# A change to a kernel

A Trainium2 kernel in raw Bass. Each change is traced through the code before it is run; then its result is given, and at the end why.

## The inputs

From the reference program:

~~~python
kernel_name = 'mk_conv_seq_d1_conv_nchw256_r2_e01132'
_drawn_inputs = setup_inputs
def setup_inputs(seed: int=0):
    np.random.seed(seed)
    _w = jnp.asarray
    def _rec_inputs():
        import jax
        import jax.numpy as jnp
        _gk = jax.random.key(seed)
        x = 7.22e-05 + 1 * jax.random.normal(jax.random.fold_in(_gk, 1), (8, 128, 32, 32), jnp.float32)
        return x
    x = _rec_inputs()
    def _L0_conv_setup():
        import jax, jax.numpy as jnp
        import numpy as np
        B, C, CI, H, W = (8, 128, 64, 32, 32)
        key = jax.random.key(seed)
        ks = jax.random.split(key, 8)
        s = 0.05
        return {'x': jax.random.normal(ks[0], (B, C, H, W), dtype=jnp.float32), 'Wq': jax.random.normal(ks[1], (CI, C), dtype=jnp.float32) * s, 'bq': jax.random.normal(ks[2], (CI,), dtype=jnp.float32) * s, 'Wk': jax.random.normal(ks[3], (CI, C), dtype=jnp.float32) * s, 'bk': jax.random.normal(ks[4], (CI,), dtype=jnp.float32) * s, 'Wv': jax.random.normal(ks[5], (C, C), dtype=jnp.float32) * s, 'bv': jax.random.normal(ks[6], (C,), dtype=jnp.float32) * s, 'gamma': jnp.zeros((1,), dtype=jnp.float32) + 0.5}
    _L0_conv_all = _L0_conv_setup()
    _L0_conv_in = {k: v for k, v in _L0_conv_all.items() if k in ('Wq', 'bq', 'Wk', 'bk', 'Wv', 'bv', 'gamma')}
    del _L0_conv_all
    return {'x': x, 'L0_conv_Wq': _L0_conv_in['Wq'], 'L0_conv_bq': _L0_conv_in['bq'], 'L0_conv_Wk': _L0_conv_in['Wk'], 'L0_conv_bk': _L0_conv_in['bk'], 'L0_conv_Wv': _L0_conv_in['Wv'], 'L0_conv_bv': _L0_conv_in['bv'], 'L0_conv_gamma': _L0_conv_in['gamma']}
def setup_inputs(seed=0):
    import zlib
    import numpy as np
    out = dict(_drawn_inputs(seed))
    spreads = {}
    factors = {'L0_conv_bq': 4.162, 'L0_conv_bk': 8.0}
    for name, (base, spread) in spreads.items():
        noise = np.random.default_rng([zlib.crc32(name.encode()), seed]).standard_normal(out[name].shape)
        drawn = base * np.exp(spread * noise) if base else spread * noise
        out[name] = jnp.asarray(drawn.astype(out[name].dtype))
    for name, factor in factors.items():
        out[name] = (out[name] * factor).astype(out[name].dtype)
    return out
~~~

## The kernel

This version passes the check below.

~~~python
from contextlib import ExitStack
import concourse.bass as bass
import concourse.mybir as mybir
BATCHES = 8
CHANNELS = 128
HEAD = 64
PIXELS = 32 * 32
TILE = 128
CHUNK = 512
HALVES = PIXELS // CHUNK
TILES = PIXELS // TILE
CHUNK_TILES = CHUNK // TILE
STEPS = HALVES * TILES
ALL_STEPS = BATCHES * STEPS
CHUNKS = BATCHES * HALVES
MAXES = 2 * CHUNK_TILES
VCOLS = 2 * CHANNELS + 2
PAIR = 2
PART = PAIR * TILE
PARTS = CHUNKS * CHUNK_TILES // PAIR
PART_STEPS = ALL_STEPS // PARTS
AHEAD = 2
LAG = 2
RING = 8
IMAGES = 4
TURNED = 3
IDENTITY_MADE = 2
SETUP_MADE = 14
WARM_UP = 10
FIRST = ["k0", "q0", "k1", "q1"]
DVE_LOW = 2
SPREAD_MX, SPREAD_REST = 4, 2
EARLY = 18
EARLY_MAXES = {0: (1, 1, 1), 1: (1, 2, 1), 2: (1, 3, 1), 3: (1, 4, 1), 4: (1, 5, 1), 5: (1, 6, 2),
               6: (2, 0, 1), 7: (2, 1, 2), 8: (2, 3, 1), 9: (2, 4, 2), 10: (2, 6, 2),
               11: (3, 0, 1), 12: (3, 1, 1), 13: (3, 2, 2), 14: (3, 4, 1), 15: (3, 5, 1), 16: (3, 6, 1), 17: (3, 7, 1)}
MAX_TURNS = {0: ("mt", 0, 1), 4: ("mt", 1, 0), 8: ("mt", 1, 1)}
QK_STEPS, FIRST_QK_STEPS = (7, 11), (10, 13)
V_STEPS, FIRST_V_STEPS = (3, 15), (7, 15)
X_HI_STEPS, X_LO_STEPS = (4, 8), (5, 9)
def max_jobs(s):
    if s < EARLY:
        c, first, count = EARLY_MAXES[s]
        return [(c, i) for i in range(first, first + count)]
    chunk = (s + 14) // TILES
    return [(chunk, (s + 14) % TILES)] if chunk < CHUNKS else []
def side_jobs(s):
    b, k = divmod(s, STEPS)
    jobs = []
    if s in MAX_TURNS:
        jobs.append(MAX_TURNS[s])
    qk_steps, v_steps = (FIRST_QK_STEPS, FIRST_V_STEPS) if b == 0 else (QK_STEPS, V_STEPS)
    if k in qk_steps and b + 2 < BATCHES:
        jobs.append(("qk", b + 2, qk_steps.index(k)))
    if k in v_steps and b + 1 < BATCHES:
        jobs.append(("v", b + 1, v_steps.index(k)))
    return jobs
FIRST_MAXES = [("mx", 1, 0)]
WORK_ORDER = FIRST_MAXES + [job for s in range(ALL_STEPS)
                            for job in [("mx", c, i) for c, i in max_jobs(s)] + side_jobs(s)]
PLACE = {job: n for n, job in enumerate(WORK_ORDER)}
def bank_of(job):
    return (PLACE[job] + 1) % 2
def job_before(job):
    n = PLACE[job] - 2
    return WORK_ORDER[n] if n >= 0 else None
def low_on_dve(s):
    return s >= PART_STEPS and s % PART_STEPS == DVE_LOW
def low_count(s):
    return sum(low_on_dve(i) == low_on_dve(s) for i in range(s + 1))
FIRST_ORDER = [(0, 0), (1, 0), (0, 1), (1, 1), (2, 0), (3, 0), (2, 1), (3, 1)]
def first_bank(t, h):
    return t if t < PAIR and h == 0 else t - PAIR if h == 0 else PAIR + t % PAIR
def finish_step(part):
    return PART_STEPS * part + PART_STEPS + AHEAD
def max_count(chunk, i):
    return MAXES * chunk + i + 1
def max_place(i):
    return i // HALVES, i % HALVES
def turn_count(c, half):
    return HALVES * c + half + 1
def half_count(n, h):
    return HALVES * (n - 1) + h + 1
def loads(n, each=1):
    return 16 * each * ((n + 1) // 2 if n % 2 else n // 2)
def wait(engine, semaphore, count):
    if count > 0:
        engine.wait_ge(semaphore, count)
def attention_program(nc, x, x_turned, w_turned, biases, bv, gamma, out):
    fp32 = mybir.dt.float32
    fp32r = mybir.dt.float32r
    bf16 = mybir.dt.bfloat16
    ALU = mybir.AluOpType
    ACT = mybir.ActivationFunctionType
    AX = mybir.AxisListType
    x_dram = x.rearrange("b c h w -> b c (h w)")
    with ExitStack() as ctx:
        def sbuf(name, shape, dtype):
            return ctx.enter_context(nc.sbuf_tensor(name, shape, dtype))
        def psum(name, shape, dtype):
            return ctx.enter_context(nc.psum_tensor(name, shape, dtype))
        def sem(name):
            return ctx.enter_context(nc.semaphore(name))
        identity = sbuf("identity", [128, 128], fp32)
        identity_r = sbuf("identity_r", [128, 128], fp32r)
        w_v_plain = sbuf("w_v_plain", [CHANNELS, CHANNELS], fp32)
        w_qk_t = sbuf("w_qk_t", [CHANNELS, 2 * HEAD], fp32)
        w_qk_hi = sbuf("w_qk_hi", [CHANNELS, 2 * HEAD], fp32r)
        w_qk_lo = sbuf("w_qk_lo", [CHANNELS, 2 * HEAD], fp32r)
        w_v_t = sbuf("w_v_t", [CHANNELS, CHANNELS], fp32)
        w_kk_t = sbuf("w_kk_t", [CHANNELS, 2 * HEAD], fp32)
        w_qq_t = sbuf("w_qq_t", [CHANNELS, 2 * HEAD], fp32)
        all_biases = sbuf("all_biases", [2 * HEAD, 3], fp32)
        b_kk, b_qq, b_qk = (all_biases[:, i:i + 1] for i in range(3))
        exp_of_identity = sbuf("exp_of_identity", [128, 1], fp32)
        b_v = sbuf("b_v", [128, CHANNELS], fp32)
        gamma_col = sbuf("gamma_col", [128, 1], fp32)
        gamma_bv = sbuf("gamma_bv", [128, CHANNELS], fp32)
        x_sb = sbuf("x_sb", [CHANNELS, IMAGES, PIXELS], fp32)
        x_turned_sb = sbuf("x_turned_sb", [TILE, TURNED, TILES, CHANNELS], fp32)
        x_hi = sbuf("x_hi", [CHANNELS, PIXELS], fp32r)
        x_lo = sbuf("x_lo", [CHANNELS, PIXELS], fp32r)
        q_first = sbuf("q_first", [HEAD, CHUNK], fp32)
        v_first = sbuf("v_first", [TILE, CHUNK_TILES, CHANNELS], fp32)
        qk_hi = sbuf("qk_hi", [2 * HEAD, PIXELS], fp32r)
        qk_lo = sbuf("qk_lo", [2 * HEAD, PIXELS], fp32r)
        q_hihi = [sbuf(f"q_hihi{p}", [128, PIXELS], fp32r) for p in range(2)]
        k_hilo = [sbuf(f"k_hilo{p}", [128, PIXELS], fp32r) for p in range(2)]
        q_lomax = [sbuf(f"q_lomax{p}", [128, PIXELS], fp32r) for p in range(2)]
        k_hione = [sbuf(f"k_hione{p}", [128, PIXELS], fp32r) for p in range(2)]
        values = [sbuf(f"values{p}", [TILE, TILES, VCOLS], fp32r) for p in range(2)]
        values_b = [sbuf(f"values_b{p}", [TILE, TILES, CHANNELS + 2], bf16) for p in range(2)]
        neg_max = sbuf("neg_max", [TILE, TILES, 2], fp32)
        neg_max_r = sbuf("neg_max_r", [TILE, TILES], fp32r)
        weight = sbuf("weight", [TILE, RING, CHUNK], fp32)
        weight_hi = sbuf("weight_hi", [TILE, RING, CHUNK], fp32r)
        weight_lo = sbuf("weight_lo", [TILE, RING, CHUNK], bf16)
        low_sum = sbuf("low_sum", [TILE, 2, PAIR, CHANNELS], fp32)
        one_over = sbuf("one_over", [TILE, 2, PAIR], fp32)
        with_x = sbuf("with_x", [TILE, PAIR, CHANNELS], fp32)
        y_sb = sbuf("y_sb", [TILE, HALVES, CHUNK_TILES, CHANNELS], fp32)
        scores = psum("scores", [TILE, 2, CHUNK], fp32)
        sums = psum("sums", [TILE, CHUNK_TILES, CHUNK], fp32)
        work = psum("work", [128, 2 * CHUNK], fp32)
        w_kk_loaded = sem("w_kk_loaded")
        w_qq_loaded = sem("w_qq_loaded")
        w_qk_loaded = sem("w_qk_loaded")
        biases_loaded = sem("biases_loaded")
        rest_loaded = sem("rest_loaded")
        first_x_loaded = [sem(f"first_x_loaded{h}") for h in range(HALVES)]
        x_loaded = [sem(f"x_loaded{i}") for i in range(IMAGES)]
        x_turned_loaded = [sem(f"x_turned_loaded{i}") for i in range(TURNED)]
        spread_mx = [sem(f"spread_mx{p}") for p in range(2)]
        spread_first = [sem(f"spread_first{h}") for h in range(HALVES)]
        spread_rest = [sem(f"spread_rest{p}") for p in range(2)]
        last_stored = sem("last_stored")
        y_stored = [sem(f"y_stored{h}") for h in range(HALVES)]
        pool_setup = sem("pool_setup")
        first_q_lo_done = sem("first_q_lo_done")
        w_split = sem("w_split")
        x_lo_done = sem("x_lo_done")
        first_v_lo_done = sem("first_v_lo_done")
        values_b_done = sem("values_b_done")
        weight_lo_pool_done = sem("weight_lo_pool_done")
        with_bias_done = sem("with_bias_done")
        first_done = sem("first_done")
        qk_done = sem("qk_done")
        v_done = sem("v_done")
        mx_done = sem("mx_done")
        mt_done = sem("mt_done")
        scores_done = sem("scores_done")
        hi_step = sem("hi_step")
        sums_done = sem("sums_done")
        first_hi_done = sem("first_hi_done")
        first_ones_done = sem("first_ones_done")
        first_q_done = sem("first_q_done")
        first_v_done = sem("first_v_done")
        w_v_ready = sem("w_v_ready")
        x_hi_done = sem("x_hi_done")
        qk_hi_done = sem("qk_hi_done")
        v_hi_done = sem("v_hi_done")
        weight_hi_done = sem("weight_hi_done")
        low_sum_done = sem("low_sum_done")
        max_rows_done = sem("max_rows_done")
        max_row_sent = [sem(f"max_row_sent{p}") for p in range(2)]
        first_lo_done = sem("first_lo_done")
        qk_lo_done = sem("qk_lo_done")
        v_lo_done = sem("v_lo_done")
        neg_max_done = sem("neg_max_done")
        neg_max_r_done = sem("neg_max_r_done")
        weight_lo_done = sem("weight_lo_done")
        first_v_rest_done = sem("first_v_rest_done")
        first_q_rest_done = sem("first_q_rest_done")
        total_done = sem("total_done")
        one_over_done = sem("one_over_done")
        y_done = sem("y_done")
        with_x_done = sem("with_x_done")
        block = ctx.enter_context(nc.Block())
        def bank(i):
            return work[:, i * CHUNK:(i + 1) * CHUNK]
        def chunk(h):
            return slice(h * CHUNK, (h + 1) * CHUNK)
        def tile(t):
            return slice(t * TILE, (t + 1) * TILE)
        def part_tile(kt, it):
            return slice(kt * PART + it * TILE, kt * PART + (it + 1) * TILE)
        def part_banks(u):
            return slice(u % 2 * PAIR, (u % 2 + 1) * PAIR)
        def key_tile(s, kt):
            return s % PART_STEPS * PAIR + kt
        def quarter(half):
            return slice(half * CHUNK_TILES, (half + 1) * CHUNK_TILES)
        def image(n):
            return x_sb[:, n % IMAGES]
        def by_tiles(place):
            return place.rearrange("p (t c) -> p t c", c=CHANNELS)
        def wait_x(engine, n):
            if n > 0:
                engine.wait_ge(x_loaded[n % IMAGES], 16 * (n // IMAGES + (n % IMAGES > 0)))
            else:
                for h in range(HALVES):
                    engine.wait_ge(first_x_loaded[h], 16)
        def wait_spread_mx(engine, n):
            if n > 1:
                engine.wait_ge(spread_mx[n % 2], 16 * SPREAD_MX * (n // 2))
            else:
                for h in range(HALVES):
                    engine.wait_ge(spread_first[h], 16 * SPREAD_MX)
        def wait_max_row(engine, c, half=1):
            if c < HALVES:
                engine.wait_ge(max_rows_done, turn_count(c, half))
            else:
                engine.wait_ge(max_row_sent[c % 2], 16 * CHUNK_TILES * (c // 2))
        def wait_low(engine, s):
            engine.wait_ge(weight_lo_done if low_on_dve(s) else weight_lo_pool_done, low_count(s))
        def wait_lo_summed(engine, s):
            if s >= 0:
                engine.wait_ge(sums_done, s // PART_STEPS + 1)
        def store_last(engine, it):
            engine.wait_ge(y_done, PAIR * (PARTS - 1) + it + 1)
            at = PAIR + it
            engine.dma_start(out[BATCHES - 1][:, CHUNK_TILES + at], y_sb[:, 1, at]).then_inc(last_stored, 16)
        @block.sync
        def _(sp):
            def load_x(n):
                sp.dma_start(image(n), x_dram[n]).then_inc(x_loaded[n % IMAGES], 16)
            def load_x_turned(n):
                wait(sp, y_done, CHUNK_TILES * HALVES * (n - TURNED + 1))
                sp.dma_start(x_turned_sb[:, n % TURNED], x_turned[n]).then_inc(x_turned_loaded[n % TURNED], 16)
            def spread(n):
                p = n % 2
                sp.wait_ge(qk_hi_done, half_count(n, HALVES - 1))
                wait(sp, scores_done, STEPS * (n - 1))
                sp.dma_start(k_hilo[p][0:HEAD, :].bitcast(fp32), qk_hi[HEAD:2 * HEAD, :].bitcast(fp32)).then_inc(spread_mx[p], 16)
                sp.dma_start(q_hihi[p][0:HEAD, :].bitcast(fp32), qk_hi[0:HEAD, :].bitcast(fp32)).then_inc(spread_mx[p], 16)
                sp.dma_start(q_hihi[p][HEAD:2 * HEAD, :].bitcast(fp32), qk_hi[0:HEAD, :].bitcast(fp32)).then_inc(spread_mx[p], 16)
                sp.wait_ge(qk_lo_done, half_count(n, HALVES - 1))
                sp.dma_start(k_hilo[p][HEAD:2 * HEAD, :].bitcast(fp32), qk_lo[HEAD:2 * HEAD, :].bitcast(fp32)).then_inc(spread_mx[p], 16)
                sp.dma_start(q_lomax[p][0:HEAD, :].bitcast(fp32), qk_lo[0:HEAD, :].bitcast(fp32)).then_inc(spread_rest[p], 16)
                sp.dma_start(k_hione[p][0:HEAD, :].bitcast(fp32), qk_hi[HEAD:2 * HEAD, :].bitcast(fp32)).then_inc(spread_rest[p], 16)
            def spread_by_halves():
                for h in range(HALVES):
                    cols = chunk(h)
                    sp.wait_ge(qk_hi_done, half_count(1, h))
                    sp.dma_start(k_hilo[1][0:HEAD, cols].bitcast(fp32), qk_hi[HEAD:2 * HEAD, cols].bitcast(fp32)).then_inc(spread_first[h], 16)
                    sp.dma_start(q_hihi[1][0:HEAD, cols].bitcast(fp32), qk_hi[0:HEAD, cols].bitcast(fp32)).then_inc(spread_first[h], 16)
                    sp.dma_start(q_hihi[1][HEAD:2 * HEAD, cols].bitcast(fp32), qk_hi[0:HEAD, cols].bitcast(fp32)).then_inc(spread_first[h], 16)
                    sp.wait_ge(qk_lo_done, half_count(1, h))
                    sp.dma_start(k_hilo[1][HEAD:2 * HEAD, cols].bitcast(fp32), qk_lo[HEAD:2 * HEAD, cols].bitcast(fp32)).then_inc(spread_first[h], 16)
                sp.dma_start(q_lomax[1][0:HEAD, :].bitcast(fp32), qk_lo[0:HEAD, :].bitcast(fp32)).then_inc(spread_rest[1], 16)
                sp.dma_start(k_hione[1][0:HEAD, :].bitcast(fp32), qk_hi[HEAD:2 * HEAD, :].bitcast(fp32)).then_inc(spread_rest[1], 16)
            def send_max_row(c):
                n, h = divmod(c, HALVES)
                sp.wait_ge(neg_max_r_done, HALVES * HALVES + c - 1)
                wait(sp, scores_done, STEPS * (n - 2) + TILES * (h + 1))
                for t in range(CHUNK_TILES):
                    at = h * CHUNK_TILES + t
                    row = q_lomax[n % 2][HEAD:HEAD + 1, tile(at)].bitcast(fp32)
                    sp.dma_start(row.rearrange("a (i b) -> a i b", b=1),
                                 neg_max_r[:, at:at + 1].bitcast(fp32)).then_inc(max_row_sent[c % 2], 16)
            def store_y(c):
                sp.wait_ge(y_done, CHUNK_TILES * (c + 1))
                sp.dma_start(out[c // HALVES][:, quarter(c % HALVES)], y_sb[:, c % HALVES]).then_inc(y_stored[c % HALVES], 16)
            sp.dma_start(x_sb[:, 0, chunk(0)], x_dram[0][:, chunk(0)]).then_inc(first_x_loaded[0], 16)
            sp.dma_start(all_biases[:, :], biases).then_inc(biases_loaded, 16)
            sp.dma_start(x_sb[:, 0, chunk(1)], x_dram[0][:, chunk(1)]).then_inc(first_x_loaded[1], 16)
            sp.dma_start(w_v_plain[:, :], w_turned[3]).then_inc(rest_loaded, 16)
            sp.dma_start(w_qk_t[:, :], w_turned[2]).then_inc(w_qk_loaded, 16)
            sp.dma_start(b_v[:, :], bv.rearrange("(a c) -> a c", a=1).broadcast_to([128, CHANNELS])).then_inc(rest_loaded, 16)
            sp.dma_start(gamma_col[:, :], gamma.rearrange("(p a) -> p a", a=1).broadcast_to([128, 1])).then_inc(rest_loaded, 16)
            load_x(1)
            for h in range(HALVES):
                sp.wait_ge(first_hi_done, FIRST.index(f"k{h}") + 1)
                sp.dma_start(k_hione[0][0:HEAD, chunk(h)].bitcast(fp32), k_hilo[0][0:HEAD, chunk(h)].bitcast(fp32)).then_inc(first_ones_done, 16)
            for n in range(2, IMAGES):
                load_x(n)
            load_x_turned(0)
            spread_by_halves()
            load_x_turned(1)
            for b in range(BATCHES):
                if b > 0:
                    send_max_row(2 * b + 1)
                    store_y(2 * b - 1)
                    if b + IMAGES - 1 < BATCHES:
                        load_x(b + IMAGES - 1)
                    if b + 1 < BATCHES:
                        load_x_turned(b + 1)
                if b + 1 < BATCHES:
                    send_max_row(2 * b + 2)
                if b + 2 < BATCHES:
                    spread(b + 2)
                store_y(2 * b)
            sp.wait_ge(y_done, PAIR * (PARTS - 1))
            sp.dma_start(out[BATCHES - 1][:, CHUNK_TILES:CHUNK_TILES + PAIR], y_sb[:, 1, 0:PAIR]).then_inc(last_stored, 16)
            store_last(sp, 0)
            sp.wait_ge(y_stored[0], 16 * BATCHES)
            sp.wait_ge(y_stored[1], 16 * (BATCHES - 1))
            sp.wait_ge(last_stored, 16 * (1 + PAIR))
        @block.gpsimd
        def _(pool):
            pool.memset(identity[:, :], 0.0).then_inc(pool_setup, 1)
            pool.wait_ge(pool_setup, 1)
            pool.affine_select(out=identity[:, :], in_=identity[:, :], compare_op=ALU.not_equal, fill=1.0,
                               base=0, pattern=[[-1, 128]], channel_multiplier=1).then_inc(pool_setup, 1)
            pool.wait_ge(pool_setup, IDENTITY_MADE)
            pool.tensor_scalar(identity_r[:, :], identity[:, :], 0.0, 1.0, ALU.add, ALU.mult).then_inc(pool_setup, 1)
            made = IDENTITY_MADE + 1
            for p in range(2):
                pool.wait_ge(pool_setup, made)
                pool.memset(values[p][:, :, 2 * CHANNELS:VCOLS].bitcast(fp32), 1.0).then_inc(pool_setup, 1)
                pool.memset(values_b[p][:, :, CHANNELS:CHANNELS + 2], 1.0).then_inc(pool_setup, 1)
                pool.wait_ge(pool_setup, made + 2)
                pool.memset(q_lomax[p][HEAD:128, :].bitcast(fp32), 0.0).then_inc(pool_setup, 1)
                pool.memset(k_hione[p][HEAD:128, :].bitcast(fp32), 0.0).then_inc(pool_setup, 1)
                pool.wait_ge(pool_setup, made + 4)
                pool.memset(k_hione[p][HEAD:HEAD + 1, :].bitcast(fp32), 1.0).then_inc(pool_setup, 1)
                made += 5
            pool.wait_ge(first_q_done, 1)
            pool.tensor_tensor(q_lomax[0][0:HEAD, chunk(0)], q_first[:, :], q_hihi[0][0:HEAD, chunk(0)],
                               ALU.subtract).then_inc(first_q_lo_done, 1)
            pool.wait_ge(pool_setup, made)
            pool.wait_ge(rest_loaded, 3 * 16)
            pool.tensor_scalar(gamma_bv[:, :], b_v[:, :], gamma_col[:, :], 1.0, ALU.mult, ALU.mult).then_inc(pool_setup, 1)
            pool.wait_ge(pool_setup, SETUP_MADE)
            def rest_of_x(n, h):
                pool.wait_ge(x_hi_done, half_count(n - 1, h))
                if n > 2:
                    pool.wait_ge(qk_done, half_count(n - 1, h))
                pool.tensor_tensor(x_lo[:, chunk(h)], image(n)[:, chunk(h)], x_hi[:, chunk(h)],
                                   ALU.subtract).then_inc(x_lo_done, 1)
            def first_v_rest():
                pool.wait_ge(first_v_done, 1)
                pool.wait_ge(v_hi_done, 1)
                pool.tensor_tensor(values[0][:, quarter(0), 0:CHANNELS], v_first[:, :],
                                   values[0][:, quarter(0), CHANNELS:2 * CHANNELS], ALU.subtract).then_inc(first_v_lo_done, 1)
            def short_values(n, half):
                pool.wait_ge(v_hi_done, HALVES * n + half + 1)
                pool.tensor_scalar(values_b[n % 2][:, quarter(half), 0:CHANNELS],
                                   values[n % 2][:, quarter(half), CHANNELS:2 * CHANNELS].bitcast(fp32), 0.0, 1.0,
                                   ALU.add, ALU.mult).then_inc(values_b_done, 1)
            def low_weights(s):
                pool.wait_ge(weight_hi_done, s + 1)
                wait_lo_summed(pool, s - RING)
                r = s % RING
                pool.tensor_tensor(weight_lo[:, r], weight[:, r], weight_hi[:, r], ALU.subtract).then_inc(weight_lo_pool_done, 1)
            def add_bias(c):
                n, h = divmod(c, HALVES)
                pool.wait_ge(x_turned_loaded[n % TURNED], 16 * (n // TURNED + 1))
                place = x_turned_sb[:, n % TURNED, quarter(h)]
                bias = gamma_bv[:, :].rearrange("p (a c) -> p a c", a=1).broadcast_to([TILE, CHUNK_TILES, CHANNELS])
                pool.tensor_tensor(place, place, bias, ALU.add).then_inc(with_bias_done, 1)
            pool.wait_ge(w_qk_loaded, 16)
            pool.tensor_scalar(w_qk_hi[:, :], w_qk_t[:, :], 0.0, 1.0, ALU.add, ALU.mult).then_inc(w_split, 1)
            pool.wait_ge(w_split, 1)
            pool.tensor_tensor(w_qk_lo[:, :], w_qk_t[:, :], w_qk_hi[:, :], ALU.subtract).then_inc(w_split, 1)
            first_v_rest()
            short_values(0, 0)
            low_weights(0)
            for s in range(ALL_STEPS):
                b, k = divmod(s, STEPS)
                if s + 1 < ALL_STEPS and not low_on_dve(s + 1):
                    low_weights(s + 1)
                if s == 0:
                    short_values(0, 1)
                if k == 0 and b > 0:
                    short_values(b, 1)
                if k == (10 if b == 0 else 6) and b + 1 < BATCHES:
                    short_values(b + 1, 0)
                if s == 4:
                    add_bias(0)
                if k == (8 if b == 0 else 1):
                    add_bias(HALVES * b + 1)
                if k in X_LO_STEPS and b + 2 < BATCHES:
                    rest_of_x(b + 2, X_LO_STEPS.index(k))
                if k == 13 and b + 1 < BATCHES:
                    add_bias(HALVES * (b + 1))
        @block.tensor
        def _(pe):
            def wait_read_out(job):
                name, n, i = job
                if name == "mx":
                    pe.wait_ge(neg_max_done, max_count(n, i))
                elif name == "qk":
                    pe.wait_ge(qk_lo_done, half_count(n, i))
                elif name == "v":
                    pe.wait_ge(v_lo_done, half_count(n, i))
                elif name == "mt":
                    pe.wait_ge(max_rows_done, turn_count(n, i))
            def take_bank(job):
                held = job_before(job)
                if held is None:
                    pe.wait_ge(first_q_done if bank_of(job) == 1 else first_q_rest_done, 1)
                else:
                    wait_read_out(held)
                return bank(bank_of(job))
            def project_qk(n, h, place):
                if n == 1:
                    pe.wait_ge(w_qk_loaded, 16)
                    wait_x(pe, n)
                    last = pe.matmul(place, w_qk_t[:, :], image(n)[:, chunk(h)], start=True, stop=True)
                else:
                    pe.wait_ge(w_split, 2)
                    pe.wait_ge(x_lo_done, half_count(n - 1, h))
                    pe.matmul(place, w_qk_hi[:, :], x_hi[:, chunk(h)], start=True, stop=False)
                    pe.matmul(place, w_qk_lo[:, :], x_hi[:, chunk(h)], start=False, stop=False)
                    last = pe.matmul(place, w_qk_hi[:, :], x_lo[:, chunk(h)], start=False, stop=True)
                last.then_inc(qk_done, 1)
            def project_v(n, half, place):
                for t in range(CHUNK_TILES):
                    last = pe.matmul(place[:, tile(t)], image(n)[:, tile(half * CHUNK_TILES + t)], w_v_t[:, :],
                                     start=True, stop=True)
                last.then_inc(v_done, 1)
            def max_scores(n, t, h, place):
                p = n % 2
                pe.matmul(place, q_hihi[p][:, tile(t)], k_hilo[p][:, chunk(h)], start=True, stop=True).then_inc(mx_done, 1)
            def turn_max(c, tiles, place):
                for t in tiles:
                    at = (c % HALVES) * CHUNK_TILES + t
                    last = pe.transpose(place[0:1, tile(t)].bitcast(fp32r), neg_max_r[:, at:at + 1], identity_r[:, :])
                last.then_inc(mt_done, 1)
            def do_max(c, i):
                n, h = divmod(c, HALVES)
                if n == 1 and h == 0 and i < HALVES:
                    pe.wait_ge(spread_first[i], 16 * SPREAD_MX)
                elif n > 1 and h == 0 and i == 0:
                    wait_spread_mx(pe, n)
                tile_of, keys = max_place(i)
                max_scores(n, h * CHUNK_TILES + tile_of, keys, take_bank(("mx", c, i)))
            def do_job(job):
                name, n, i = job
                place = take_bank(job)
                if name == "qk":
                    project_qk(n, i, place)
                elif name == "v":
                    wait_x(pe, n)
                    project_v(n, i, place)
                elif name == "mt":
                    pe.wait_ge(neg_max_r_done, turn_count(n, i))
                    turn_max(n, range(i * PAIR, (i + 1) * PAIR), place)
            def score_tile(s):
                b, k = divmod(s, STEPS)
                h, half, p = k // TILES, k % TILES // PART_STEPS, b % 2
                if s % PART_STEPS == 0:
                    wait_max_row(pe, HALVES * b + h, half)
                if s == TILES:
                    pe.wait_ge(first_q_rest_done, 1)
                if k == 0 and b > 0:
                    pe.wait_ge(spread_rest[p], loads(b, SPREAD_REST))
                wait(pe, weight_hi_done, s - 1)
                at = h * CHUNK + half * PART
                queries = slice(at, at + PART)
                for kt in range(PAIR):
                    keys = tile(key_tile(s, kt))
                    place = scores[:, s % 2, kt * PART:(kt + 1) * PART]
                    pe.matmul(place, k_hilo[p][:, keys], q_hihi[p][:, queries], start=True, stop=False)
                    last = pe.matmul(place, k_hione[p][:, keys], q_lomax[p][:, queries], start=False, stop=True)
                last.then_inc(scores_done, 1)
            def sums_hi(s):
                b, k = divmod(s, STEPS)
                u, j, p, r = s // PART_STEPS, s % PART_STEPS, b % 2, s % RING
                if k in (0, 2):
                    if b > 0:
                        pe.wait_ge(v_lo_done, half_count(b, k // 2))
                    elif k == 0:
                        pe.wait_ge(first_v_lo_done, 1)
                    else:
                        pe.wait_ge(first_v_rest_done, 1)
                if j == 0:
                    wait(pe, y_done, PAIR * (u - 1))
                pe.wait_ge(weight_hi_done, s + 1)
                for kt in range(PAIR):
                    for it in range(PAIR):
                        last = pe.matmul(sums[:, u % 2 * PAIR + it, 0:VCOLS], weight_hi[:, r, part_tile(kt, it)],
                                         values[p][:, key_tile(s, kt)], start=(j == 0 and kt == 0), stop=False)
                last.then_inc(hi_step, 1)
            def sums_lo(s):
                b, p, u = s // STEPS, s // STEPS % 2, s // PART_STEPS
                steps = range(s - PART_STEPS + 1, s + 1)
                pe.wait_ge(values_b_done, HALVES * (b + 1))
                for i in steps:
                    wait_low(pe, i)
                for it in range(PAIR):
                    for i in steps:
                        for kt in range(PAIR):
                            last = pe.matmul(sums[:, u % 2 * PAIR + it, CHANNELS:VCOLS], weight_lo[:, i % RING, part_tile(kt, it)],
                                             values_b[p][:, key_tile(i, kt)], start=False, stop=(i == s and kt == 1))
                last.then_inc(sums_done, 1)
            def keep_busy(turns, place):
                for _ in range(turns):
                    pe.transpose(place[:, 0:128], identity[:, :], identity[:, :])
            pe.wait_ge(pool_setup, IDENTITY_MADE)
            keep_busy(WARM_UP, sums[:, 0])
            def project_first(name):
                h = int(name[1])
                place = scores[:, h] if name[0] == "k" else bank(1 - h)
                pe.wait_ge(first_x_loaded[h], 16)
                pe.matmul(place, (w_kk_t if name[0] == "k" else w_qq_t)[:, :],
                          x_sb[:, 0, chunk(h)], start=True, stop=True).then_inc(first_done, 1)
            for name in FIRST[:3]:
                pe.wait_ge(w_kk_loaded if name[0] == "k" else w_qq_loaded, 16)
                project_first(name)
            def first_max(n):
                t, h = FIRST_ORDER[n]
                if n >= CHUNK_TILES:
                    pe.wait_ge(neg_max_done, n - CHUNK_TILES + 1)
                max_scores(0, t, h, sums[:, first_bank(t, h)])
            pe.wait_ge(first_hi_done, FIRST.index("q0") + 1)
            pe.wait_ge(first_lo_done, 1)
            first_max(0)
            first_max(1)
            pe.wait_ge(first_lo_done, HALVES)
            first_max(2)
            first_max(3)
            pe.wait_ge(w_v_ready, 1)
            project_v(0, 0, scores[:, 0])
            first_max(4)
            first_max(5)
            first_max(6)
            pe.wait_ge(neg_max_r_done, 1)
            pe.wait_ge(pool_setup, SETUP_MADE)
            turn_max(0, range(PAIR), scores[:, 1])
            first_max(7)
            project_first(FIRST[3])
            pe.wait_ge(first_q_lo_done, 1)
            pe.wait_ge(first_ones_done, HALVES * 16)
            pe.wait_ge(first_v_done, 1)
            for s in range(AHEAD):
                score_tile(s)
            pe.wait_ge(neg_max_done, CHUNK_TILES + PAIR + 1)
            project_v(0, 1, sums[:, PAIR])
            pe.wait_ge(first_hi_done, len(FIRST))
            for name, c, i in FIRST_MAXES:
                do_max(c, i)
            for s in range(ALL_STEPS + LAG):
                if s + AHEAD < ALL_STEPS:
                    score_tile(s + AHEAD)
                if s < ALL_STEPS:
                    for c, i in max_jobs(s):
                        do_max(c, i)
                if s < PART_STEPS:
                    if s == 0:
                        pe.wait_ge(neg_max_done, CHUNK_TILES + PAIR)
                    sums_hi(s)
                elif PART_STEPS + LAG <= s < ALL_STEPS:
                    if s == PART_STEPS + LAG:
                        pe.wait_ge(qk_lo_done, HALVES)
                    sums_hi(s - LAG)
                if LAG <= s < ALL_STEPS and (s - LAG) % PART_STEPS == PART_STEPS - 1:
                    sums_lo(s - LAG)
                if s == 1:
                    pe.wait_ge(neg_max_done, MAXES)
                    project_qk(1, 0, sums[:, PAIR + 1])
                if s == 2:
                    pe.wait_ge(first_v_rest_done, 1)
                    project_qk(1, 1, sums[:, PAIR])
                if s < ALL_STEPS:
                    for job in side_jobs(s):
                        do_job(job)
            p, u = (BATCHES - 1) % 2, PARTS - 1
            pe.wait_ge(weight_hi_done, ALL_STEPS)
            for it in range(PAIR):
                place = sums[:, u % 2 * PAIR + it]
                for i in range(ALL_STEPS - LAG, ALL_STEPS):
                    for kt in range(PAIR):
                        pe.matmul(place[:, 0:VCOLS], weight_hi[:, i % RING, part_tile(kt, it)],
                                  values[p][:, key_tile(i, kt)], start=False, stop=False)
                for i in range(ALL_STEPS - PART_STEPS, ALL_STEPS):
                    if it == 0:
                        wait_low(pe, i)
                    for kt in range(PAIR):
                        last = pe.matmul(place[:, CHANNELS:VCOLS], weight_lo[:, i % RING, part_tile(kt, it)],
                                         values_b[p][:, key_tile(i, kt)], start=False, stop=(i == ALL_STEPS - 1 and kt == 1))
                last.then_inc(sums_done, 1)
        @block.scalar
        def _(act):
            act.dma_start(w_kk_t[:, :], w_turned[0]).then_inc(w_kk_loaded, 16)
            act.dma_start(w_qq_t[:, :], w_turned[1]).then_inc(w_qq_loaded, 16)
            act.wait_ge(pool_setup, IDENTITY_MADE)
            act.activation(exp_of_identity[:, :], identity[:, 0:1], ACT.Exp)
            def round_qk(n, h, place):
                act.wait_ge(qk_done, half_count(n, h))
                if h == 0 and n > 1:
                    act.wait_ge(spread_rest[(n - 1) % 2], loads(n - 1, SPREAD_REST))
                    wait_spread_mx(act, n - 1)
                act.activation(qk_hi[:, chunk(h)], place, ACT.Identity, bias=b_qk).then_inc(qk_hi_done, 1)
            def round_x(n, h):
                wait_x(act, n)
                if n > 2:
                    act.wait_ge(qk_done, half_count(n - 1, h))
                act.activation(x_hi[:, chunk(h)], image(n)[:, chunk(h)], ACT.Copy).then_inc(x_hi_done, 1)
            def round_v(n, half, place):
                act.wait_ge(v_done, HALVES * n + half + 1)
                act.activation(values[n % 2][:, quarter(half), CHANNELS:2 * CHANNELS], by_tiles(place),
                               ACT.Copy).then_inc(v_hi_done, 1)
            def write_max_rows(count, at, first, last, place):
                act.wait_ge(mt_done, count)
                act.activation(q_lomax[0][HEAD:HEAD + 1, at + first:at + last], place[0:1, first:last], ACT.Copy).then_inc(max_rows_done, 1)
            def do_job(job):
                name, n, i = job
                if name == "qk":
                    round_qk(n, i, bank(bank_of(job)))
                elif name == "v":
                    round_v(n, i, bank(bank_of(job)))
                elif name == "mt":
                    write_max_rows(turn_count(n, i), n * CHUNK, i * PART, (i + 1) * PART, bank(bank_of(job)))
            def exponentials(s):
                r = s % RING
                act.wait_ge(scores_done, s + 1)
                if s >= RING:
                    wait_low(act, s - RING)
                act.activation(weight[:, r], scores[:, s % 2], ACT.Exp)
                wait(act, hi_step, s - RING + 1)
                act.activation(weight_hi[:, r], scores[:, s % 2], ACT.Exp).then_inc(weight_hi_done, 1)
            def take_low_sum(u):
                act.wait_ge(sums_done, u + 1)
                wait(act, total_done, u - 1)
                act.activation(low_sum[:, u % 2], sums[:, part_banks(u), 0:CHANNELS], ACT.Copy).then_inc(low_sum_done, 1)
            act.wait_ge(biases_loaded, 16)
            def first_k(h):
                act.wait_ge(first_done, FIRST.index(f"k{h}") + 1)
                act.activation(k_hilo[0][:, chunk(h)], scores[:, h], ACT.Identity, bias=b_kk).then_inc(first_hi_done, 1)
            def first_q(h, place):
                act.wait_ge(first_done, FIRST.index(f"q{h}") + 1)
                act.activation(q_hihi[0][:, chunk(h)], place, ACT.Identity, bias=b_qq).then_inc(first_hi_done, 1)
            first_k(0)
            first_q(0, bank(1))
            first_k(1)
            act.activation(q_first[:, :], bank(1)[0:HEAD, :], ACT.Identity, bias=all_biases[0:HEAD, 1:2]).then_inc(first_q_done, 1)
            act.wait_ge(rest_loaded, 3 * 16)
            act.activation(w_v_t[:, :], w_v_plain[:, :], ACT.Copy, scale=gamma_col[:, :]).then_inc(w_v_ready, 1)
            round_v(0, 0, scores[:, 0])
            act.activation(v_first[:, :], by_tiles(scores[:, 0]), ACT.Copy).then_inc(first_v_done, 1)
            act.wait_ge(pool_setup, SETUP_MADE)
            write_max_rows(1, 0, 0, PART, scores[:, 1])
            exponentials(0)
            first_q(1, bank(0))
            round_v(0, 1, sums[:, PAIR])
            exponentials(1)
            for s in range(ALL_STEPS):
                b, k = divmod(s, STEPS)
                if s + AHEAD < ALL_STEPS:
                    exponentials(s + AHEAD)
                if s in (1, 2):
                    round_qk(1, s - 1, sums[:, PAIR + 2 - s])
                if s >= LAG and (s - LAG) % PART_STEPS == PART_STEPS - 1:
                    take_low_sum((s - LAG) // PART_STEPS)
                for job in side_jobs(s):
                    do_job(job)
                if k in X_HI_STEPS and b + 2 < BATCHES:
                    round_x(b + 2, X_HI_STEPS.index(k))
            store_last(act, 1)
        @block.vector
        def _(dve):
            def rest_of_qk(n, h, place):
                dve.wait_ge(qk_hi_done, half_count(n, h))
                dve.scalar_tensor_tensor(qk_lo[:, chunk(h)], place, b_qk, qk_hi[:, chunk(h)],
                                         ALU.add, ALU.subtract).then_inc(qk_lo_done, 1)
            def rest_of_v(n, half, place):
                dve.wait_ge(v_hi_done, HALVES * n + half + 1)
                dve.tensor_tensor(values[n % 2][:, quarter(half), 0:CHANNELS], by_tiles(place),
                                  values[n % 2][:, quarter(half), CHANNELS:2 * CHANNELS], ALU.subtract).then_inc(v_lo_done, 1)
            def maximum(t, h, place):
                dve.reduce_max(neg_max[:, t, h:h + 1], place, AX.X, negate=True).then_inc(neg_max_done, 1)
            def round_second(half):
                cols = slice(CHUNK_TILES + half * PAIR, CHUNK_TILES + (half + 1) * PAIR)
                dve.wait_ge(neg_max_done, MAXES + CHUNK_TILES * (half + 1))
                dve.tensor_reduce(neg_max_r[:, cols], neg_max[:, cols], AX.X, ALU.min).then_inc(neg_max_r_done, 1)
            def round_max(c):
                cols = quarter(c % HALVES)
                dve.wait_ge(neg_max_done, MAXES * (c + 1))
                if c < 2 * HALVES:
                    dve.wait_ge(mt_done, HALVES * (c - 1))
                else:
                    wait_max_row(dve, c - HALVES)
                dve.tensor_reduce(neg_max_r[:, cols], neg_max[:, cols], AX.X, ALU.min).then_inc(neg_max_r_done, 1)
            def do_max(c, i):
                n, h = divmod(c, HALVES)
                dve.wait_ge(mx_done, max_count(c, i))
                tile_of, keys = max_place(i)
                maximum(h * CHUNK_TILES + tile_of, keys, bank(bank_of(("mx", c, i))))
                if c == 1 and i % CHUNK_TILES == CHUNK_TILES - 1:
                    round_second(i // CHUNK_TILES)
                if c > 1 and i == MAXES - 1:
                    round_max(c)
            def do_job(job):
                name, n, i = job
                if name == "qk":
                    rest_of_qk(n, i, bank(bank_of(job)))
                elif name == "v":
                    rest_of_v(n, i, bank(bank_of(job)))
            def low_weights(s):
                r = s % RING
                dve.wait_ge(weight_hi_done, s + 1)
                wait_lo_summed(dve, s - RING)
                dve.tensor_tensor(weight_lo[:, r], weight[:, r], weight_hi[:, r], ALU.subtract).then_inc(weight_lo_done, 1)
            def add_low(u):
                dve.wait_ge(low_sum_done, u + 1)
                place = sums[:, part_banks(u), CHANNELS:2 * CHANNELS]
                dve.tensor_tensor(place, place, low_sum[:, u % 2], ALU.add).then_inc(total_done, 1)
            def invert(u):
                dve.wait_ge(low_sum_done, u + 1)
                wait(dve, y_done, PAIR * (u - 1))
                dve.reciprocal(one_over[:, u % 2], sums[:, part_banks(u), 2 * CHANNELS]).then_inc(one_over_done, 1)
            def finish(u):
                c, half = divmod(u, 2)
                n, h = divmod(c, HALVES)
                dve.wait_ge(with_bias_done, c + 1)
                dve.wait_ge(one_over_done, u + 1)
                dve.wait_ge(total_done, u + 1)
                if half == 0:
                    wait(dve, y_stored[h], 16 * n)
                for it in range(PAIR):
                    at = half * PAIR + it
                    dve.scalar_tensor_tensor(y_sb[:, h, at], sums[:, u % 2 * PAIR + it, CHANNELS:2 * CHANNELS],
                                             one_over[:, u % 2, it:it + 1], x_turned_sb[:, n % TURNED, h * CHUNK_TILES + at],
                                             ALU.mult, ALU.add).then_inc(y_done, 1)
            dve.wait_ge(biases_loaded, 16)
            def first_lo(h):
                dve.wait_ge(first_hi_done, FIRST.index(f"k{h}") + 1)
                low = slice(HEAD, 2 * HEAD)
                dve.scalar_tensor_tensor(k_hilo[0][low, chunk(h)], scores[low, h], all_biases[low, 0:1],
                                         k_hilo[0][low, chunk(h)], ALU.add, ALU.subtract).then_inc(first_lo_done, 1)
            def first_maximum(n):
                t, h = FIRST_ORDER[n]
                dve.wait_ge(mx_done, n + 1)
                maximum(t, h, sums[:, first_bank(t, h)])
            def first_round_max(half):
                cols = slice(half * PAIR, (half + 1) * PAIR)
                dve.wait_ge(neg_max_done, CHUNK_TILES * (half + 1))
                dve.tensor_reduce(neg_max_r[:, cols], neg_max[:, cols], AX.X, ALU.min).then_inc(neg_max_r_done, 1)
            first_lo(0)
            first_maximum(0)
            first_lo(1)
            for n in range(1, CHUNK_TILES):
                first_maximum(n)
            first_round_max(0)
            for n in range(CHUNK_TILES, MAXES):
                first_maximum(n)
            first_round_max(1)
            dve.wait_ge(first_hi_done, len(FIRST))
            dve.scalar_tensor_tensor(q_lomax[0][0:HEAD, chunk(1)], bank(0)[0:HEAD, :], all_biases[0:HEAD, 1:2],
                                     q_hihi[0][0:HEAD, chunk(1)], ALU.add, ALU.subtract).then_inc(first_q_rest_done, 1)
            for name, c, i in FIRST_MAXES:
                do_max(c, i)
            dve.wait_ge(v_hi_done, HALVES)
            dve.tensor_tensor(values[0][:, quarter(1), 0:CHANNELS], by_tiles(sums[:, PAIR]),
                              values[0][:, quarter(1), CHANNELS:2 * CHANNELS], ALU.subtract).then_inc(first_v_rest_done, 1)
            for s in range(ALL_STEPS):
                b, k = divmod(s, STEPS)
                if s > 0:
                    for job in side_jobs(s - 1):
                        do_job(job)
                for c, i in max_jobs(s):
                    do_max(c, i)
                if s in (1, 2):
                    rest_of_qk(1, s - 1, sums[:, PAIR + 2 - s])
                if s + 1 < ALL_STEPS and low_on_dve(s + 1):
                    low_weights(s + 1)
                if s >= LAG and (s - LAG) % PART_STEPS == PART_STEPS - 1:
                    u = (s - LAG) // PART_STEPS
                    invert(u)
                    add_low(u)
                for u in range(PARTS - 1):
                    if finish_step(u) == s:
                        finish(u)
            u, half = PARTS - 1, 1
            n, h = BATCHES - 1, HALVES - 1
            def last_inverse(it):
                dve.wait_ge(sums_done, u + it + 1)
                wait(dve, y_done, PAIR * (u - 1))
                dve.reciprocal(one_over[:, u % 2, it:it + 1],
                               sums[:, u % 2 * PAIR + it, 2 * CHANNELS:2 * CHANNELS + 1]).then_inc(one_over_done, 1)
            def last_with_x(it):
                dve.wait_ge(one_over_done, u + it + 1)
                dve.scalar_tensor_tensor(with_x[:, it], sums[:, u % 2 * PAIR + it, 0:CHANNELS], one_over[:, u % 2, it:it + 1],
                                         x_turned_sb[:, n % TURNED, h * CHUNK_TILES + PAIR + it],
                                         ALU.mult, ALU.add).then_inc(with_x_done, 1)
            def last_y(it):
                dve.wait_ge(with_x_done, it + 1)
                dve.scalar_tensor_tensor(y_sb[:, h, PAIR + it], sums[:, u % 2 * PAIR + it, CHANNELS:2 * CHANNELS],
                                         one_over[:, u % 2, it:it + 1], with_x[:, it], ALU.mult, ALU.add).then_inc(y_done, 1)
            dve.wait_ge(with_bias_done, CHUNKS)
            for it in range(PAIR):
                last_inverse(it)
                last_with_x(it)
                last_y(it)
_GIVEN = ["x", "L0_conv_Wq", "L0_conv_bq", "L0_conv_Wk", "L0_conv_bk", "L0_conv_Wv", "L0_conv_bv", "L0_conv_gamma"]
_OUT = (BATCHES, TILE, TILES, CHANNELS)
def kernel(**inputs):
    import numpy as np
    import concourse.bacc as bacc
    from concourse.bass_utils import run_bass_kernel_spmd
    nc = bacc.Bacc("TRN2", target_bir_lowering=False, num_devices=1)
    arrays, args = {}, []
    given = {name: np.asarray(inputs[name]) for name in _GIVEN}
    wq, wk, wv = (given[f"L0_conv_W{letter}"].T for letter in "qkv")
    bq, bk = given["L0_conv_bq"], given["L0_conv_bk"]
    tiled = given["x"].reshape(BATCHES, CHANNELS, TILES, TILE)
    laid = {"x": given["x"], "x_turned": tiled.transpose(0, 3, 2, 1),
            "w_turned": np.stack([np.concatenate(pair, axis=1) for pair in ((wk, wk), (wq, wq), (wq, wk))] + [wv]),
            "biases": np.stack([np.concatenate(pair) for pair in ((bk, bk), (bq, bq), (bq, bk))], axis=1),
            "bv": given["L0_conv_bv"], "gamma": given["L0_conv_gamma"]}
    for name, array in laid.items():
        a = np.ascontiguousarray(array)
        arrays[f"in_{name}"] = a
        args.append(nc.dram_tensor(f"in_{name}", a.shape, mybir.dt.from_np(a.dtype), kind="ExternalInput").ap())
    args.append(nc.dram_tensor("out_0", _OUT, mybir.dt.float32, kind="ExternalOutput").ap())
    attention_program(nc, *args)
    result = run_bass_kernel_spmd(nc, [arrays], core_ids=[0])
    made = result.results[0]["out_0"]
    return np.ascontiguousarray(made.transpose(0, 3, 2, 1)).reshape(BATCHES, CHANNELS, 32, 32)
~~~

## The check

Each version is built for the chip and then run in the instruction-level simulator with its race detector on. The run must end, and the outputs must be finite and agree with the reference within bounds. A version can fail by a data race, a semaphore race, a deadlock, NaN or inf, wrong values, a read of memory that it has not written, or a refusal by the build. The simulator fills memory that was never written with NaN and refuses most reads of bytes that still belong to an earlier tile.

## Change 1, to the kernel above

~~~diff
--- before.py
+++ after.py
@@ -462,6 +462,8 @@
                 h, half, p = k // TILES, k % TILES // PART_STEPS, b % 2
                 if s % PART_STEPS == 0:
                     wait_max_row(pe, HALVES * b + h, half)
+                if s == AHEAD:
+                    pe.wait_ge(first_lo_done, HALVES)
                 if s == TILES:
                     pe.wait_ge(first_q_rest_done, 1)
                 if k == 0 and b > 0:
@@ -523,12 +525,12 @@
                 t, h = FIRST_ORDER[n]
                 if n >= CHUNK_TILES:
                     pe.wait_ge(neg_max_done, n - CHUNK_TILES + 1)
-                max_scores(0, t, h, sums[:, first_bank(t, h)])
+                pe.matmul(sums[:, first_bank(t, h)], q_hihi[0][0:HEAD, tile(t)], k_hilo[0][0:HEAD, chunk(h)],
+                          start=True, stop=True).then_inc(mx_done, 1)
             pe.wait_ge(first_hi_done, FIRST.index("q0") + 1)
-            pe.wait_ge(first_lo_done, 1)
             first_max(0)
             first_max(1)
-            pe.wait_ge(first_lo_done, HALVES)
+            pe.wait_ge(first_hi_done, FIRST.index("k1") + 1)
             first_max(2)
             first_max(3)
             pe.wait_ge(w_v_ready, 1)
@@ -544,6 +546,7 @@
             pe.wait_ge(first_q_lo_done, 1)
             pe.wait_ge(first_ones_done, HALVES * 16)
             pe.wait_ge(first_v_done, 1)
+            pe.wait_ge(first_lo_done, 1)
             for s in range(AHEAD):
                 score_tile(s)
             pe.wait_ge(neg_max_done, CHUNK_TILES + PAIR + 1)
@@ -749,11 +752,10 @@
                 dve.wait_ge(neg_max_done, CHUNK_TILES * (half + 1))
                 dve.tensor_reduce(neg_max_r[:, cols], neg_max[:, cols], AX.X, ALU.min).then_inc(neg_max_r_done, 1)
             first_lo(0)
-            first_maximum(0)
-            first_lo(1)
-            for n in range(1, CHUNK_TILES):
+            for n in range(CHUNK_TILES):
                 first_maximum(n)
             first_round_max(0)
+            first_lo(1)
             for n in range(CHUNK_TILES, MAXES):
                 first_maximum(n)
             first_round_max(1)
~~~

### Trace

1. Hunks in order.
   - `score_tile`: at `s == AHEAD` (2) a new wait, `first_lo_done >= 2`.
   - `first_max`: the contraction shrinks to partitions 0–63 of `q_hihi[0]` and `k_hilo[0]`; the output is still `sums[:, first_bank(t, h)]`, with `mx_done` +1.
   - PE prologue: the wait `first_lo_done >= 1` is removed, and `first_lo_done >= HALVES` becomes `first_hi_done >= 3`.
   - Before the first score tiles: a new wait `first_lo_done >= 1`.
   - DVE: `first_lo(1)` moves from after `first_maximum(0)` to after `first_round_max(0)`.

2. New operands. `q_hihi[0][0:HEAD, tile(t)]` is [64, 128] and `k_hilo[0][0:HEAD, chunk(h)]` is [64, 512], both fp32r, both starting at partition 0. The output is 128×512 fp32, one bank. Both were written by ACT: `first_k(0)`, `first_q(0)`, `first_k(1)` give `first_hi_done` 1, 2, 3. `first_max(0)` waits for 2 and `first_max(2)` for 3. Tiles 0–3 lie in query chunk 0. `first_lo` writes `k_hilo[0][low, ...]` with `low` = 64–127, disjoint from the new reads. Legal and ordered.

3. Does the shorter contraction spoil the maxima? It drops the q_hi·k_lo term, a small residue. The same rounded maximum is subtracted from every key of a query, in numerator and denominator alike, so it cancels in the softmax. No value fault.

4. Do score tiles see finished low halves? PART_STEPS = 128 / 32 = 4. `score_tile(0)` uses key tiles 0, 1 and `score_tile(1)` tiles 2, 3, all in chunk 0, covered by `first_lo_done >= 1`. `score_tile(2)` uses tiles 4, 5 in chunk 1, covered by the wait at `s == AHEAD`. Closed for SBUF.

5. Could moving `first_lo(1)` cause a cycle? It waits only for `first_hi_done >= 3`, from ACT's `first_k(1)`. PE's `first_max(4)` to `first_max(7)` need `neg_max_done` 1 to 4, all raised before it on DVE. The `s == 2` wait is met once it runs. DVE's `first_maximum(4)` follows, with PE's matmul not waiting on it. No deadlock.

6. The removed waits also guarded PSUM. `first_lo(h)` reads `scores[low, h]`, i.e. partitions 64–127 of the bank. Who overwrites bank 0? `project_v(0, 0, scores[:, 0])` writes all 128 partitions. What orders it after `first_lo(0)`? PE has waited for `first_hi_done >= 2`, then 3, then `w_v_ready >= 1`. `first_max(0)` to `first_max(3)` have n < CHUNK_TILES, so no `neg_max_done` wait comes before it. `w_v_ready` comes from ACT after `rest_loaded`, and ACT up to there waits on `first_done`, never on a DVE semaphore. The first DVE-derived wait on PE is in `first_max(4)`, after `project_v`. Previously `first_lo_done >= HALVES` closed this; now nothing does. It is an unordered TensorE write against a VectorE read of the same bank and quadrants 2 and 3. The Trainium skill's PSUM page says hardware does not arbitrate such an overlap, and that PSUM must be guarded per bank × quadrant with semaphores.

7. Bank 1: `turn_max(0, range(PAIR), scores[:, 1])` starts after `neg_max_r_done >= 1`, raised by `first_round_max(0)`, now before `first_lo(1)`. It writes only `place[0:1, ...]`, partition 0, while `first_lo(1)` reads 64–127. The bytes and quadrants differ; that pair is not a fault by the quadrant rule.

8. Still bank 1: `score_tile(1)` writes `scores[:, 1, ...]` over all partitions. Waits before it include `neg_max_r_done >= 1` (step 7), `neg_max_done` up to 4 (`first_max(7)`), `first_q_lo_done`, `first_ones_done`, `first_v_done`, `first_lo_done >= 1`, and `max_rows_done >= 1`. The last chains through ACT to `mt_done`; `first_q_lo_done` chains through Pool to `first_q_done`; `first_ones_done` to `first_hi_done`. The wait on 1 proves `first_lo(0)`, not `first_lo(1)`. `wait(pe, weight_hi_done, 0)` does nothing. The `first_lo_done >= 2` wait stands one tile later, at `s == 2`. So `score_tile(1)` against the read in `first_lo(1)` is a second unordered pair.

9. Weighing: the operands, SBUF reads, counts and progress hold. Two write-after-read orders on `scores` are gone: `project_v(0, 0)` over `first_lo(0)`, met first, and `score_tile(1)` over `first_lo(1)`. On likely timing the reads finish before the writes, so values might come out right, but no semaphore orders them, and the race detector is on. The forecast is a data race, first on `scores[:, 0]`.

Verdict before the run: it fails with a data race (chance of passing: 7 in 100).

### Result

The version failed with a data race.

~~~text
PsumBankConflict: PSUM bank conflict (core 0): PE WRITE(scores) and the earlier DVE READ(scores) both use PSUM bank 0, partitions 64-95, and nothing orders them: the earlier instruction is DVE instruction #1 and engine PE is only synchronized with DVE instructions through #0.
Prior Instruction I-4064 : DVE TensorScalarPtr wait:S[first_hi_done]>=1 out=[dt.float32r@k_hilo0_set+65536:[[1024, 64], [1, 512]]] in=[dt.float32@scores_set+65536:[[1024, 64], [1, 512]], dt.float32@all_biases_set+192:[[3, 64], [1, 1]], dt.float32r@k_hilo0_set+65536:[[1024, 64], [1, 512]]] op0=AluOpType.add reverse0=False op1=AluOpType.subtract reverse1=False apply_transpose=False is_tensor_scalar_addr=False is_scalar_tensor_tensor=True is_tensor_tensor_scan=False negate_second_output=False  update:S[first_lo_done]++1
Current Instruction I-719 :  PE Matmult wait:S[w_v_ready]>=1 out=[dt.float32@scores_set:[[1024, 128], [1, 128]]] in=[dt.float32@w_v_t_set:[[128, 128], [1, 128]], dt.float32@x_sb_set:[[4096, 128], [1, 128]]] start_tensor_calc=True stop_tensor_calc=True tile_size=(128, 128) tile_position=(0, 0) 
~~~

## Why change 1 failed

Another version passed the same check. Against the failing version:

~~~diff
--- before.py
+++ after.py
@@ -462,8 +462,6 @@
                 h, half, p = k // TILES, k % TILES // PART_STEPS, b % 2
                 if s % PART_STEPS == 0:
                     wait_max_row(pe, HALVES * b + h, half)
-                if s == AHEAD:
-                    pe.wait_ge(first_lo_done, HALVES)
                 if s == TILES:
                     pe.wait_ge(first_q_rest_done, 1)
                 if k == 0 and b > 0:
@@ -534,21 +532,22 @@
             first_max(2)
             first_max(3)
             pe.wait_ge(w_v_ready, 1)
+            pe.wait_ge(first_lo_done, 1)
             project_v(0, 0, scores[:, 0])
             first_max(4)
             first_max(5)
             first_max(6)
             pe.wait_ge(neg_max_r_done, 1)
             pe.wait_ge(pool_setup, SETUP_MADE)
-            turn_max(0, range(PAIR), scores[:, 1])
+            turn_max(0, range(PAIR), bank(0))
             first_max(7)
-            project_first(FIRST[3])
             pe.wait_ge(first_q_lo_done, 1)
             pe.wait_ge(first_ones_done, HALVES * 16)
             pe.wait_ge(first_v_done, 1)
-            pe.wait_ge(first_lo_done, 1)
-            for s in range(AHEAD):
-                score_tile(s)
+            score_tile(0)
+            pe.wait_ge(first_lo_done, HALVES)
+            score_tile(1)
+            project_first(FIRST[3])
             pe.wait_ge(neg_max_done, CHUNK_TILES + PAIR + 1)
             project_v(0, 1, sums[:, PAIR])
             pe.wait_ge(first_hi_done, len(FIRST))
@@ -654,7 +653,7 @@
             round_v(0, 0, scores[:, 0])
             act.activation(v_first[:, :], by_tiles(scores[:, 0]), ACT.Copy).then_inc(first_v_done, 1)
             act.wait_ge(pool_setup, SETUP_MADE)
-            write_max_rows(1, 0, 0, PART, scores[:, 1])
+            write_max_rows(1, 0, 0, PART, bank(0))
             exponentials(0)
             first_q(1, bank(0))
             round_v(0, 1, sums[:, PAIR])
~~~

In `first_lo(0)`, DVE reads `scores[low, 0]`: partitions 64–127 of PSUM bank 0. `project_v(0, 0, scores[:, 0])` writes all 128 partitions of that bank.

In the kernel before the change, PE waited for `first_lo_done` at 1 and then at `HALVES` before that write. The change dropped the first and replaced the second with a wait on `first_hi_done`, raised by ACT. The `w_v_ready` wait before `project_v` is also ACT's, and ACT's stream up to there waits on PE, Pool and DMA semaphores, not on DVE. `first_max(0)` to `first_max(3)` take no `neg_max_done` wait.

So when PE reaches I-719 it is "only synchronized with DVE instructions through #0", while the read, I-4064, is DVE instruction #1. The re-added `pe.wait_ge(first_lo_done, 1)` stands after the write.

The repair puts `pe.wait_ge(first_lo_done, 1)` directly before `project_v(0, 0, scores[:, 0])`: a cure, since the semaphore is attached to the reading instruction. It also puts `first_lo_done >= HALVES` before `score_tile(1)`.

The deciding rule is in the message and on the skill's PSUM page: two engines on one bank × quadrant need an order. That page says hardware neither arbitrates nor stalls, so a chip is exposed too, whenever the accesses overlap; whether they would overlap there is not run.

The trace in hindsight. The forecast was right. Step 6 decided it: it named the pair in the message, the same bank, and the lost waits. Step 8's second pair, `score_tile(1)` against `first_lo(1)`, follows from the code but was not reached by the run; the passing version lacks it, because `pe.wait_ge(first_lo_done, HALVES)` stands before `score_tile(1)`. The message names partitions 64-95, the first of the two quadrants that step 6 gave. The passing run agrees with steps 2 and 3 on the shorter contraction.

To carry over. When a wait is removed because its consumer no longer reads the produced SBUF data, check whether the same semaphore also ordered a later write to the PSUM bank that the producer reads, and keep a wait before that write.
